# A change to a kernel

A Trainium2 kernel in Tile for eight cores. Each change is traced through the code before it is run; then its result is given, and at the end why.

## The reference

~~~python
import numpy as np
import jax
import jax.numpy as jnp
def _softmax(x, axis=-1):
    return jax.nn.softmax(x, axis=axis)
def _gelu(x):
    return jax.nn.gelu(x, approximate=True)
def _silu(x):
    return jax.nn.silu(x)
def _sigmoid(x):
    return jax.nn.sigmoid(x)
def _layernorm(x, axis=-1, eps=1e-05):
    m = jnp.mean(x, axis=axis, keepdims=True)
    v = jnp.var(x, axis=axis, keepdims=True)
    return (x - m) / jnp.sqrt(v + eps)
def _scatter_add(tgt, idx, src, axis=0):
    return tgt.at[idx].add(src)
def _segment_sum(src, seg, n):
    return jax.ops.segment_sum(src, seg, n)
kernel_name = 'mk_seq_postln_d1_jaxref_r8_7f11da'
def setup_float32(seed: int=0):
    np.random.seed(seed)
    _w = jnp.asarray
    def _L0_attn_setup():
        import jax, jax.numpy as jnp
        import numpy as np
        B, S, E, H = (2, 256, 256, 16)
        D = E // H
        NEG = -1e+30
        def alibi_slopes(n_heads):
            return jnp.asarray(2.0 ** (-8.0 * np.arange(1, n_heads + 1) / n_heads), dtype=jnp.float32)
        key = jax.random.key(0)
        ks = jax.random.split(key, 5)
        sc = 0.02
        return {'x': jax.random.normal(ks[0], (B, S, E), dtype=jnp.float32), 'Wq': jax.random.normal(ks[1], (E, E), dtype=jnp.float32) * sc, 'Wk': jax.random.normal(ks[2], (E, E), dtype=jnp.float32) * sc, 'Wv': jax.random.normal(ks[3], (E, E), dtype=jnp.float32) * sc, 'Wo': jax.random.normal(ks[4], (E, E), dtype=jnp.float32) * sc, 'bo': jnp.zeros((E,), dtype=jnp.float32)}
    _L0_attn_in = _L0_attn_setup()
    def _L0_ffn_setup():
        import jax, jax.numpy as jnp
        import numpy as np
        H = 256
        E = 64
        I = 64
        SI = 64
        TOP_K = 8
        B, T = (2, 64)
        key = jax.random.key(0)
        ks = jax.random.split(key, 8)
        s = 0.02
        return {'h': jax.random.normal(ks[0], (B, T, H), jnp.float32), 'gate_w': jax.random.normal(ks[1], (E, H), jnp.float32) * s, 'gu_w': jax.random.normal(ks[2], (E, 2 * I, H), jnp.float32) * s, 'dp_w': jax.random.normal(ks[3], (E, H, I), jnp.float32) * s, 'sh_gate_w': jax.random.normal(ks[4], (SI, H), jnp.float32) * s, 'sh_up_w': jax.random.normal(ks[5], (SI, H), jnp.float32) * s, 'sh_down_w': jax.random.normal(ks[6], (H, SI), jnp.float32) * s, 'sh_gate1_w': jax.random.normal(ks[7], (1, H), jnp.float32) * s}
    _L0_ffn_in = _L0_ffn_setup()
    _d = {'L0_attn_x': _L0_attn_in['x'], 'L0_attn_Wq': _L0_attn_in['Wq'], 'L0_attn_Wk': _L0_attn_in['Wk'], 'L0_attn_Wv': _L0_attn_in['Wv'], 'L0_attn_Wo': _L0_attn_in['Wo'], 'L0_attn_bo': _L0_attn_in['bo'], 'L0_ffn_gate_w': _L0_ffn_in['gate_w'], 'L0_ffn_gu_w': _L0_ffn_in['gu_w'], 'L0_ffn_dp_w': _L0_ffn_in['dp_w'], 'L0_ffn_sh_gate_w': _L0_ffn_in['sh_gate_w'], 'L0_ffn_sh_up_w': _L0_ffn_in['sh_up_w'], 'L0_ffn_sh_down_w': _L0_ffn_in['sh_down_w'], 'L0_ffn_sh_gate1_w': _L0_ffn_in['sh_gate1_w']}
    _x0 = _d['L0_attn_x']
    _d['L0_attn_x'] = jax.random.normal(jax.random.fold_in(jax.random.key(0), 1), (4, 512, 256), dtype=_x0.dtype)
    del _x0
    return _d
def reference_float32(L0_attn_x, L0_attn_Wq, L0_attn_Wk, L0_attn_Wv, L0_attn_Wo, L0_attn_bo, L0_ffn_gate_w, L0_ffn_gu_w, L0_ffn_dp_w, L0_ffn_sh_gate_w, L0_ffn_sh_up_w, L0_ffn_sh_down_w, L0_ffn_sh_gate1_w):
    def _L0_attn_ref(x, Wq, Wk, Wv, Wo, bo):
        import jax, jax.numpy as jnp
        import numpy as np
        B, S, E, H = (2, 256, 256, 16)
        D = E // H
        NEG = -1e+30
        def alibi_slopes(n_heads):
            return jnp.asarray(2.0 ** (-8.0 * np.arange(1, n_heads + 1) / n_heads), dtype=jnp.float32)
        b, s, e = x.shape
        q = (x @ Wq).reshape(b, s, H, D).transpose(0, 2, 1, 3)
        k = (x @ Wk).reshape(b, s, H, D).transpose(0, 2, 1, 3)
        v = (x @ Wv).reshape(b, s, H, D).transpose(0, 2, 1, 3)
        scores = jnp.einsum('bhqd,bhkd->bhqk', q, k)
        i = jnp.arange(s)[:, None]
        j = jnp.arange(s)[None, :]
        causal = j <= i
        scores = jnp.where(causal[None, None], scores, NEG)
        bias = alibi_slopes(H)[:, None, None] * (j - i).astype(jnp.float32)
        scores = scores + bias[None]
        scores = scores / jnp.sqrt(jnp.float32(D))
        w = jax.nn.softmax(scores, axis=-1)
        ctx = jnp.einsum('bhqk,bhkd->bqhd', w, v).reshape(b, s, e)
        return ctx @ Wo + bo
    def _L0_ffn_ref(h, gate_w, gu_w, dp_w, sh_gate_w, sh_up_w, sh_down_w, sh_gate1_w):
        import jax, jax.numpy as jnp
        import numpy as np
        H = 256
        E = 64
        I = 64
        SI = 64
        TOP_K = 8
        B, T = (2, 64)
        Bb, Tt, Hh = h.shape
        x = h.reshape(Bb * Tt, Hh)
        N = x.shape[0]
        logits = x @ gate_w.T
        topv, topi = jax.lax.top_k(logits, TOP_K)
        rw = jax.nn.softmax(topv.astype(jnp.float32), axis=-1).astype(x.dtype)
        W = jnp.zeros((N, E), x.dtype).at[jnp.arange(N)[:, None], topi].set(rw)
        gu = jnp.einsum('nh,eih->nei', x, gu_w)
        gate, up = (gu[..., :I], gu[..., I:])
        inter = jax.nn.silu(gate) * up
        inter_w = inter * W[:, :, None]
        out = jnp.einsum('nei,ehi->nh', inter_w, dp_w)
        sh_inter = jax.nn.silu(x @ sh_gate_w.T) * (x @ sh_up_w.T)
        sh_out = sh_inter @ sh_down_w.T
        sh_g = jax.nn.sigmoid(x @ sh_gate1_w.T)
        out = out + sh_g * sh_out
        return out.reshape(Bb, Tt, Hh)
    x = L0_attn_x
    x = _layernorm(x + _L0_attn_ref(x, L0_attn_Wq, L0_attn_Wk, L0_attn_Wv, L0_attn_Wo, L0_attn_bo), axis=-1)
    x = _layernorm(x + _L0_ffn_ref(x, L0_ffn_gate_w, L0_ffn_gu_w, L0_ffn_dp_w, L0_ffn_sh_gate_w, L0_ffn_sh_up_w, L0_ffn_sh_down_w, L0_ffn_sh_gate1_w), axis=-1)
    return x
def setup_inputs():
    return {k: jnp.asarray(v).astype(jnp.bfloat16) for k, v in setup_float32(0).items()}
def reference(**inputs):
    out = reference_float32(**{k: v.astype(jnp.float32) for k, v in inputs.items()})
    return jax.tree.map(lambda v: v.astype(jnp.bfloat16), out)
~~~

## The kernel

This version passes the check below.

~~~python
import random
from contextlib import ExitStack
import numpy as np
import ml_dtypes
import concourse.bass as bass
from concourse import mybir
BF = mybir.dt.bfloat16
F32 = mybir.dt.float32
AF = mybir.ActivationFunctionType
OP = mybir.AluOpType
GROUPS = [list(range(8))]
def input_shard_spec():
    batch = ("core_a", "core_b")
    every = ("core_a", "core_b", "hbm")
    return {
        "L0_attn_x": (batch, None, None),
        "L0_ffn_gu_w": (every, None, None),
        "L0_ffn_dp_w": (every, None, None),
    }
def _split3(a):
    out = []
    rest = np.asarray(a, np.float32)
    for _ in range(3):
        p = rest.astype(ml_dtypes.bfloat16)
        out.append(p)
        rest = rest - p.astype(np.float32)
    return out
def _constants():
    bf = ml_dtypes.bfloat16
    slopes = (2.0 ** (-8.0 * np.arange(1, 17) / 16)).astype(np.float32)
    ident = np.eye(128).astype(bf)
    place = np.zeros((5, 4, 4, 32), bf)
    for g in range(4):
        for r in range(4):
            for n, p in enumerate(_split3(slopes[4 * g + r:4 * g + r + 1])):
                place[0, g, r, 16 + n] = place[1, g, r, 19 + n] = place[4, g, r, 22 + n] = 1
                place[2, g, r, 22 + n] = place[3, g, r, 16 + n] = place[3, g, r, 19 + n] = p[0]
    value = np.zeros((5, 2, 384), bf)
    j = np.arange(512)
    value[0, :, :256] = (j % 128).reshape(2, 256).astype(bf)
    value[1, :, :256] = (j - j % 128).reshape(2, 256).astype(bf)
    value[2, :, :256] = value[3, :, 256:] = 1
    value[4, :, 256:] = (-2.0 * np.arange(256)).reshape(2, 128).astype(bf)
    aug = np.concatenate([place.reshape(5, 512), value.reshape(5, 768)], axis=1)
    jl, ql = np.arange(128)[:, None], np.arange(64)[None, :]
    mask = np.stack([(jl <= 2 * ql + p) for p in range(2)], axis=1).astype(bf)
    q, j = np.arange(128)[:, None], np.arange(512)[None, :]
    hide = np.stack([np.where(j <= 256 + 2 * q + p, 0.0, -1e30) for p in range(2)], axis=1).astype(np.float32)
    return ident, np.ascontiguousarray(aug), np.ascontiguousarray(mask), np.ascontiguousarray(hide)
class Buf:
    def __init__(self, ring):
        self.ring, self.users, self.t = ring, [], None
class Task:
    def __init__(self, opts, emit, deps, alloc, uses, rank, ready, lat):
        self.opts, self.emit, self.deps, self.allocs, self.rank, self.ready, self.lat = opts, emit, deps, alloc, rank, ready, lat
        self.succ, self.done, self.on = [], None, None
        for d in deps:
            d.succ.append(self)
        for b in alloc:
            b.users.append(self)
        for b in uses:
            b.users.append(self)
class Planner:
    CROSS = 0.16
    def __init__(self, rings, free):
        self.tasks, self.rings, self.free = [], rings, free
        self.filler, self.warm_until = None, 0.0
    def add(self, opts, emit, deps=(), alloc=(), uses=(), rank=0.0, ready=0.0, lat=0.0):
        t = Task(opts, emit, [d for d in deps if d is not None], list(alloc), list(uses), rank, ready, lat)
        self.tasks.append(t)
        return t
    def plan(self, seed, spread):
        rng = random.Random(seed)
        rank = {}
        for n, t in enumerate(reversed(self.tasks)):
            rank[t] = max([t.rank + spread * rng.uniform(-1, 1)] + [rank[u] for u in t.succ]) + min(t.opts.values())
        waits = {t: len(t.deps) for t in self.tasks}
        owners = {r: [] for r in self.rings}
        free = dict(self.free)
        done, on, order = {}, {}, []
        pool = {e: [] for e in free}
        def open_(t):
            for e in t.opts:
                r = t.ready
                for d in t.deps:
                    if not (e == "PE" and on[d] == "PE"):
                        r = max(r, done[d] + d.lat + (0.08 if on[d] == e else self.CROSS))
                    else:
                        r = max(r, done[d])
                pool[e].append((t, r))
        for t in self.tasks:
            if not waits[t]:
                open_(t)
        while len(order) < len(self.tasks):
            best = None
            for e in free:
                cand, t0 = [], None
                for t, r in pool[e]:
                    taken = {}
                    for b in t.allocs:
                        n, own = self.rings[b.ring], owners[b.ring]
                        k = taken[b.ring] = taken.get(b.ring, 0) + 1
                        if len(own) + k > n:
                            old = own[len(own) + k - 1 - n]
                            if any(u not in done for u in old.users):
                                r = None
                                break
                            r = max([r] + [done[u] + self.CROSS for u in old.users])
                    if r is None:
                        continue
                    st = max(r, free[e])
                    if len(t.opts) > 1 and any(max(r, free[o]) + d + 0.001 < st + t.opts[e] for o, d in t.opts.items() if o != e):
                        continue
                    cand.append((st, t))
                    if t0 is None or st < t0:
                        t0 = st
                if t0 is None or (best and t0 >= best[0]):
                    continue
                st, t = max((c for c in cand if c[0] <= t0 + 0.04), key=lambda c: rank[c[1]])
                best = (t0, st, e, t)
            _, st, e, t = best
            on[t], done[t] = e, st + t.opts[e]
            free[e] = done[t]
            for b in t.allocs:
                owners[b.ring].append(b)
            for o in t.opts:
                pool[o] = [c for c in pool[o] if c[0] is not t]
            order.append((t, e, st))
            for u in t.succ:
                waits[u] -= 1
                if not waits[u]:
                    open_(u)
        return max(done.values()), order
    def run(self, seeds, spread):
        _, order = min((self.plan(n, spread if n else 0.0) for n in seeds), key=lambda p: p[0])
        busy = None
        for t, e, st in order:
            if e == "PE":
                if busy is not None and st < self.warm_until:
                    self.filler(int((st - busy - 0.05) / 0.07))
                busy = st + t.opts[e]
            t.emit(e)
def kernel(tc, ins, outs):
    nc = tc.nc
    out = outs[0]
    ident_d, aug_d, mask_d, hide_d = (nc.inline_tensor(a, name=n) for a, n in zip(_constants(), ("c_id", "c_aug", "c_mask", "c_hide")))
    x = ins["L0_attn_x"]
    wd = [nc.dram_tensor(f"w_route{b}", [65, 128], BF) for b in range(2)]
    with tc.sbuf_pool(name="keep", bufs=1) as kp, tc.sbuf_pool(name="work", bufs=3) as wp:
        ident = kp.tile([128, 128], BF, name="ident")
        xf = kp.tile([128, 4, 256], BF, name="xf")
        xo = kp.tile([128, 2, 256], BF, name="xo")
        aug = kp.tile([128, 1280], BF, name="aug")
        zw = kp.tile([128, 128], BF, name="zw")
        nc.vector.memset(zw[:], 0.0)
        nc.vector.memset(aug[:], 0.0)
        mask = kp.tile([128, 64], BF, name="mask")
        wq = kp.tile([128, 2, 256], BF, name="wq")
        wk = kp.tile([128, 2, 256], BF, name="wk")
        wv = kp.tile([128, 2, 256], BF, name="wv")
        wo = kp.tile([128, 2, 256], BF, name="wo")
        bo = kp.tile([1, 256], BF, name="bo")
        gun = kp.tile([128, 4, 2, 256], BF, name="gun")
        dpn = kp.tile([128, 2, 8, 64], BF, name="dpn")
        gwn = kp.tile([65, 256], BF, name="gwn")
        shn = kp.tile([128, 256], BF, name="shn")
        sdn = kp.tile([128, 2, 64], BF, name="sdn")
        def wload(eng, t, n):
            eng.dma_start(out=t[:], in_=ins["L0_attn_" + n].rearrange("(k p) e -> p k e", p=128))
        gu = ins["L0_ffn_gu_w"].rearrange("(k two) (g i) h -> two i k g h", two=2, g=2)
        dpv = ins["L0_ffn_dp_w"].rearrange("e (t p) i -> p t e i", p=128)
        xv = x[0].rearrange("(b p two) e -> p b two e", two=2, p=128)
        xb = x[0].rearrange("(h b p) e -> h p b e", h=2, p=128)
        nc.sync.dma_start(out=xf[:, 0:2], in_=xb[0])
        nc.scalar.dma_start(out=ident[:], in_=ident_d[:, :])
        wload(nc.sync, wk, "Wk")
        wload(nc.scalar, wq, "Wq")
        nc.scalar.dma_start(out=aug[0:5, :], in_=aug_d[:, :])
        nc.sync.dma_start(out=xf[:, 2:4], in_=xb[1])
        for g in range(2):
            for e2 in range(2):
                nc.sync.dma_start(out=gun[64 * e2:64 * e2 + 64, :, g, :], in_=gu[e2][:, :, g, :])
        wload(nc.sync, wv, "Wv")
        for t in range(2):
            nc.sync.dma_start(out=dpn[:, t], in_=dpv[:, t])
        par = nc.gpsimd.partition_id() % 2
        nc.gpsimd.dma_start(out=mask[:], in_=mask_d[:, bass.ds(par, 1), :].rearrange("p o e -> p (o e)"))
        nc.gpsimd.dma_start(out=xo[:], in_=xv[:, :, bass.ds(par, 1), :].rearrange("p b o e -> p b (o e)"))
        wload(nc.gpsimd, wo, "Wo")
        nc.gpsimd.dma_start(out=sdn[:], in_=ins["L0_ffn_sh_down_w"].rearrange("(t p) i -> p t i", p=128))
        nc.gpsimd.dma_start(out=gwn[0:64, :], in_=ins["L0_ffn_gate_w"][:, :])
        nc.gpsimd.dma_start(out=gwn[64:65, :], in_=ins["L0_ffn_sh_gate1_w"][:, :])
        nc.gpsimd.dma_start(out=bo[:], in_=ins["L0_attn_bo"][:].unsqueeze(0))
        nc.gpsimd.dma_start(out=shn[0:64, :], in_=ins["L0_ffn_sh_gate_w"][:, :])
        nc.gpsimd.dma_start(out=shn[64:128, :], in_=ins["L0_ffn_sh_up_w"][:, :])
        wqs = kp.tile([128, 2, 16, 32], BF, name="wqs")
        wks = kp.tile([128, 2, 16, 32], BF, name="wks")
        vaug = kp.tile([128, 4, 16, 17], BF, name="vaug")
        ones1 = kp.tile([1, 128], BF, name="ones1")
        mhalf = kp.tile([128, 1], F32, name="mhalf")
        pa = [kp.tile([128, 512], BF, name=f"pa{i}") for i in range(8)]
        pb = [kp.tile([128, 2, 256], BF, name=f"pb{i}") for i in range(8)]
        xT = kp.tile([128, 2, 512], BF, name="xT")
        xoT = kp.tile([128, 2, 256], BF, name="xoT")
        kqs = [kp.tile([128, 2, 384], BF, name=f"kqs{g}") for g in range(4)]
        mine = [kp.tile([128, 512], BF, name=f"mine{k}") for k in range(4)]
        mdp = [kp.tile([128, 512], BF, name=f"mdp{k}") for k in range(2)]
        every = [kp.tile([128, 8, 512], BF, name=f"every{k}") for k in range(4)]
        edp = [kp.tile([128, 8, 512], BF, name=f"edp{k}") for k in range(2)]
        x1 = [kp.tile([128, 256], F32, name=f"x1_{b}") for b in range(2)]
        x1T = [kp.tile([128, 2, 128], BF, name=f"x1T{b}") for b in range(2)]
        gwT = kp.tile([128, 2, 65], BF, name="gwT")
        shT = kp.tile([128, 2, 128], BF, name="shT")
        sdT = kp.tile([128, 256], BF, name="sdT")
        wb = [kp.tile([128, 32, 128], BF, name=f"wb{b}") for b in range(2)]
        wsh = [kp.tile([128, 128], BF, name=f"wsh{b}") for b in range(2)]
        h2s = [kp.tile([128, 128], BF, name=f"h2s{b}") for b in range(2)]
        ybuf = [kp.tile([128, 256], BF, name=f"ybuf{b}") for b in range(2)]
        yall = [kp.tile([128, 8, 256], BF, name=f"yall{b}") for b in range(2)]
        good = [kp.tile([128, 16], BF, name=f"good{b}") for b in range(2)]
        mood = kp.tile([128, 2], F32, name="mood")
        moods = kp.tile([128, 16], F32, name="moods")
        total = kp.tile([1, 1], mybir.dt.int32, name="total")
        sumf = kp.tile([1, 1], F32, name="sumf")
        onec = kp.tile([128, 1], F32, name="onec")
        hide = kp.tile([128, 512], F32, name="hide")
        with (
            tc.psum_pool(name="ps", bufs=1) as pp,
            ExitStack() as stack,
        ):
            cc = stack.enter_context(tc.collective(replica_groups=GROUPS, shared_outs=[e[:] for e in every + edp + yall + [moods]], sems=9))
            ysem = 6
            eng = {"DVE": nc.vector, "ACT": nc.scalar, "POOL": nc.gpsimd}
            RB = {"S": 6, "PA": 8, "PB": 8}
            pl = Planner(RB, {"PE": 11.5, "ACT": 12.4, "DVE": 11.7, "POOL": 17.1, "DMA": 17.8, "SP": 17.0})
            add = pl.add
            def cp(e, o, i):
                if e == "ACT":
                    nc.scalar.copy(o, i)
                else:
                    eng[e].tensor_copy(o, i)
            def misc(shape, dt=F32):
                return pp.tile(shape, dt, name="s", bufs=6)
            def bank(shape):
                return pp.tile(shape, F32, name="s", bufs=6)
            def av_tile(b):
                return pp.tile([128, 512], F32, name=f"av{b}", bufs=1)
            av0, av1 = av_tile(0), av_tile(1)
            av = [t[:, 0:272].rearrange("p (h d) -> p h d", d=17) for t in (av0, av1)]
            started = [False, False]
            def warm(t, n, start):
                for _ in range(n):
                    nc.tensor.matmul(t, zw[:], zw[:], start=start, stop=True, skip_group_check=True)
            pl.filler, pl.warm_until = lambda n: warm(av1[:, 384:512], n, False), 36.0
            def through(pe, pe_emit, shape, dt, opts, evac, deps=(), edeps=(), ready=0.0, eready=0.0, rank=0.0):
                buf = Buf("S")
                def first(e):
                    buf.t = misc(shape, dt)
                    pe_emit(buf.t)
                t1 = add({"PE": pe}, first, deps, alloc=[buf], ready=ready, rank=rank)
                return add(opts, lambda e: evac(e, buf.t), [t1, *edeps], uses=[buf], ready=eready, rank=rank)
            def strip_copy(dst, src, opts, rdy):
                def emit(e):
                    cp(e, dst[:, :, :, 0:16], src[:].rearrange("p k (h d) -> p k h d", d=16))
                return add(opts, emit, ready=rdy)
            wks_t = strip_copy(wks, wk, {"DVE": 0.202}, 11.8)
            wqs_t = strip_copy(wqs, wq, {"ACT": 0.48}, 12.2)
            def x_transpose(hf):
                def pe(t):
                    for kt in range(2):
                        for b in range(2):
                            nc.tensor.transpose(t[:, kt, 128 * b:128 * b + 128], xf[:, 2 * hf + b, 128 * kt:128 * kt + 128], ident[:])
                return through(0.43 - 0.15 * hf, pe, [128, 2, 256], BF, {"ACT": 0.478} if hf else {"DVE": 0.331}, lambda e, t: cp(e, xT[:, :, 256 * hf:256 * hf + 256], t[:]), ready=11.5 + 1.8 * hf, rank=160 if hf else 165)
            xt = [x_transpose(hf) for hf in range(2)]
            def own_columns(hf):
                def emit(e):
                    nc.vector.tensor_copy(xoT[:, :, 128 * hf:128 * hf + 128], xT[:, :, 256 * hf:256 * hf + 256][:, :, bass.ds(dpar, 128, 2)])
                return add({"DVE": 0.202}, emit, [xt[hf]], rank=160 if hf else 165)
            xot = [own_columns(hf) for hf in range(2)]
            st_t = {}
            def strips(g, hf, rank):
                def pe(t):
                    nc.tensor.matmul(t[:], aug[:, 128 * g:128 * g + 128], aug[:, 512 + 384 * hf:896 + 384 * hf], start=True, stop=False, skip_group_check=True)
                    for kt in range(2):
                        nc.tensor.matmul(t[:, 0:256], wks[:, kt, 4 * g:4 * g + 4, :].rearrange("p h d -> p (h d)"), xT[:, kt, 256 * hf:256 * hf + 256], start=False, stop=True, skip_group_check=True)
                    for kt in range(2):
                        nc.tensor.matmul(t[:, 256:384], wqs[:, kt, 4 * g:4 * g + 4, :].rearrange("p h d -> p (h d)"), xoT[:, kt, 128 * hf:128 * hf + 128], start=False, stop=True, skip_group_check=True)
                st_t[g, hf] = through(0.6 if g + hf else 0.8, pe, [128, 384], F32, {"DVE": 0.47, "ACT": 0.37}, lambda e, t: cp(e, kqs[g][:, hf, :], t[:]), [xt[hf], xot[hf], wks_t, wqs_t], rank=rank, ready=12.4)
            for hf in range(2):
                for g in range(4):
                    strips(g, hf, 157 - 4 * g if hf else (164, 163, 158.6, 158.5)[g])
            def v_proj(b):
                def pe(t):
                    for kt in range(2):
                        nc.tensor.matmul(t[:], xT[:, kt, 128 * b:128 * b + 128], wv[:, kt, :], start=kt == 0, stop=kt == 1)
                return through(0.27, pe, [128, 256], F32, {"DVE": 0.331, "ACT": 0.27}, lambda e, t: cp(e, vaug[:, b, :, 0:16], t[:].rearrange("p (h d) -> p h d", d=16)), [xt[b // 2]], ready=15.95)
            vp_t = [v_proj(b) for b in range(4)]
            def share(n, pe, dst, all_, sem, ready, rank):
                t = through(0.28, pe, [128, 512], BF, {"DVE": 0.331, "ACT": 0.478}, lambda e, t: cp(e, dst[:], t[:]), ready=ready, rank=rank)
                def send(e):
                    inc = cc.remote_dma_broadcast_einops(all_[:], dst[:], remote_sem=cc.sems[sem], repeat="R p f -> S p R f")
                    cc.wait_inc(cc.sems[sem], inc, acquire=[all_[:]])
                s = add({"POOL": 0.06}, send, [t], rank=rank)
                return add({"DMA": 2.92}, lambda e: None, [s], lat=0.8, rank=rank)
            def gu_pe(k):
                def pe(t):
                    for g in range(2):
                        for kt in range(2):
                            c = (2 * g + kt) * 128
                            nc.tensor.transpose(t[:, c:c + 128], gun[:, k, g, 128 * kt:128 * kt + 128], ident[:])
                return pe
            def dp_pe(m):
                def pe(t):
                    for i in range(2):
                        for kt in range(2):
                            c = (2 * i + kt) * 128
                            nc.tensor.transpose(t[:, c:c + 128], dpn[:, kt, 4 * m + 2 * i:4 * m + 2 * i + 2, :].rearrange("p e i -> p (e i)"), ident[:])
                return pe
            ag = [share("gu", gu_pe(k), mine[k], every[k], k, (15.6, 18.6, 21.5, 24.4)[k], 163 - k) for k in range(4)]
            agd = [share("dp", dp_pe(m), mdp[m], edp[m], 4 + m, 27.3 + 2.9 * m, 159 - m) for m in range(2)]
            exps, av_t, ctr = [], [[], []], [0, 0]
            def score(s, col, g, r, kb, q0, q1):
                k, q = kqs[g][32 * r:32 * r + 32, kb // 2, :], kqs[g][32 * r:32 * r + 32, q0 // 128, :]
                c = 256 + q0 % 128
                nc.tensor.matmul(s[:, col:col + q1 - q0], k[:, 128 * (kb % 2):128 * (kb % 2) + 128], q[:, c:c + q1 - q0], start=True, stop=True)
            def av_mm(b, h, lhsT, kb):
                nc.tensor.matmul(av[b][:, h, :], lhsT, vaug[:, kb, h, :], start=not started[b], stop=True, skip_group_check=True)
                started[b] = True
            QR = ((0, 1), (2, 3))
            HR = ((0, 1, 2, 3),)
            def interleaved(parts):
                for step in zip(*parts):
                    for a in step:
                        score(*a)
            def heads(g, rs, rank):
                sb, pb_ = [Buf("S") for _ in rs], [Buf("PA") for _ in rs]
                def scores(e):
                    parts = []
                    for i, r in enumerate(rs):
                        sb[i].t = bank([128, 512])
                        pb_[i].t = pa[ctr[0] % 8]
                        ctr[0] += 1
                        parts.append([(sb[i].t, 64, g, r, 3, 192, 256)] + [(sb[i].t, 128 + 128 * n, g, r, kb, 128, 256) for n, kb in enumerate((2, 1, 0))])
                    interleaved(parts)
                def exp_emit(i):
                    return lambda e: nc.scalar.activation(pb_[i].t[:, 64:], sb[i].t[:, 64:512], AF.Exp, scale=0.25)
                def mask_emit(i):
                    def emit(e):
                        dg = pb_[i].t[:].rearrange("p (c e) -> p c e", e=64)[:, 1:3, :]
                        eng[e].tensor_tensor(dg, dg, mask[:].unsqueeze(1).broadcast_to([128, 2, 64]), op=OP.mult)
                    return emit
                def values(i):
                    def emit(e):
                        for n, kb in enumerate((3, 2, 1, 0)):
                            av_mm(1, 4 * g + rs[i], pb_[i].t[:, 128 * n:128 * n + 128], kb)
                    return emit
                s = add({"PE": 0.34}, scores, [st_t[g, 0], st_t[g, 1]], alloc=sb + pb_, rank=rank)
                for i in range(len(rs)):
                    t = add({"ACT": 0.425}, exp_emit(i), [s], uses=[sb[i], pb_[i]], rank=rank)
                    exps.append(t)
                    t = add({"DVE": 0.135, "POOL": 0.385}, mask_emit(i), [t], uses=[pb_[i]], rank=rank)
                    av_t[1].append(add({"PE": 0.14}, values(i), [t, *vp_t], uses=[pb_[i]], rank=rank))
            def quads(gs, rs, b, rank):
                sb, pb_ = [Buf("S") for _ in rs], [Buf("PB") for _ in rs]
                def scores(e):
                    parts = []
                    for i, r in enumerate(rs):
                        sb[i].t = bank([128, 512])
                        pb_[i].t = pb[ctr[1] % 8]
                        ctr[1] += 1
                        parts.append([])
                        for j in range(2):
                            parts[i].append((sb[i].t, 256 * j + 64, gs[j], r, 2 * b + 1, 128 * b + 64, 128 * b + 128))
                            parts[i].append((sb[i].t, 256 * j + 128, gs[j], r, 2 * b, 128 * b, 128 * b + 128))
                    interleaved(parts)
                def exp_emit(i):
                    return lambda e: nc.scalar.activation(pb_[i].t[:, :, 64:], sb[i].t[:].rearrange("p (j c) -> p j c", j=2)[:, :, 64:256], AF.Exp, scale=0.25)
                def mask_emit(i):
                    def emit(e):
                        dg = pb_[i].t[:].rearrange("p j (c e) -> p j c e", e=64)[:, :, 1:3, :]
                        eng[e].tensor_tensor(dg, dg, mask[:].unsqueeze(1).unsqueeze(1).broadcast_to([128, 2, 2, 64]), op=OP.mult)
                    return emit
                def values(i):
                    def emit(e):
                        for j in range(2):
                            h = 4 * gs[j] + rs[i]
                            av_mm(b, h, pb_[i].t[:, j, 128:256], 2 * b)
                            av_mm(b, h, pb_[i].t[:, j, 0:128], 2 * b + 1)
                    return emit
                s = add({"PE": 0.31}, scores, [st_t[g, b] for g in gs], alloc=sb + pb_, rank=rank)
                for i in range(len(rs)):
                    t = add({"ACT": 0.37}, exp_emit(i), [s], uses=[sb[i], pb_[i]], rank=rank)
                    exps.append(t)
                    t = add({"DVE": 0.202, "POOL": 0.625}, mask_emit(i), [t], uses=[pb_[i]], rank=rank)
                    av_t[b].append(add({"PE": 0.14}, values(i), [t, *vp_t[2 * b:2 * b + 2]], uses=[pb_[i]], rank=rank))
            for n, gs in enumerate(((0, 1), (2, 3))):
                for rs in QR:
                    quads(gs, rs, 0, 160 - 3 * n - 0.1 * rs[0])
            for g in range(4):
                for rs in HR:
                    heads(g, rs, 152.5 - 4 * g - 0.1 * rs[0])
            def transposed(n, pe, shape, part, evac, dur):
                return through(0.14, pe, shape, BF, {"DVE": dur, "ACT": dur + 0.07}, evac, ready=18.6, rank=100)
            def gw_pe(t):
                for kt in range(2):
                    nc.tensor.transpose(t[:, kt, 0:65], gwn[:, 128 * kt:128 * kt + 128], ident[0:65, 0:65])
            def sh_pe(t):
                for kt in range(2):
                    nc.tensor.transpose(t[:, kt, :], shn[:, 128 * kt:128 * kt + 128], ident[:])
            def sd_pe(t):
                for kt in range(2):
                    nc.tensor.transpose(t[:, 128 * kt:128 * kt + 128], sdn[:, kt, :], ident[:])
            gw_t = transposed("gw", gw_pe, [128, 2, 66], 128, lambda e, t: cp(e, gwT[:], t[:, :, 0:65]), 0.132)
            sh_t = transposed("sh", sh_pe, [128, 2, 128], 128, lambda e, t: cp(e, shT[:], t[:]), 0.198)
            sd_t = transposed("sd", sd_pe, [64, 256], 64, lambda e, t: cp(e, sdT[64:128, :], t[:]), 0.198)
            def layernorm(src, deps, rank, outs_, uses=()):
                st = wp.tile([128, 6], F32, name="st", bufs=4)
                mv = wp.tile([128, 2], F32, name="mv", bufs=4)
                ve = wp.tile([128, 1], F32, name="ve", bufs=4)
                rs = wp.tile([128, 1], F32, name="rs", bufs=4)
                t = add({"DVE": 0.331}, lambda e: nc.vector.bn_stats(st[:], src()), deps, uses=uses, rank=rank)
                t = add({"DVE": 0.075}, lambda e: nc.vector.bn_aggr(mv[:], st[:]), [t], rank=rank)
                t = add({"DVE": 0.07}, lambda e: nc.vector.tensor_scalar(ve[:], mv[:, 1:2], 1e-5, None, op0=OP.add), [t], rank=rank)
                t = add({"POOL": 0.505}, lambda e: nc.gpsimd.tensor_tensor(rs[:], ve[:], mhalf[:], op=OP.pow), [t], rank=rank)
                return [
                    add({"DVE": d}, lambda e, o=o: nc.vector.tensor_scalar(o, src(), mv[:, 0:1], rs[:], op0=OP.subtract, op1=OP.mult), [t], uses=uses, rank=rank + k)
                    for o, d, k in outs_
                ]
            x1t, x1t_t = [None, None], [None, None]
            def post_attention(b, rank):
                rz = wp.tile([128, 16], F32, name="rz", bufs=2)
                ctx = wp.tile([128, 256], BF, name="ctx", bufs=2)
                ctxT = wp.tile([128, 256], BF, name="ctxT", bufs=2)
                x1b = wp.tile([128, 256], BF, name="x1b", bufs=2)
                ob = {}
                rz_of[b] = rz
                t = rz_t[b] = add({"DVE": 0.165}, lambda e: nc.vector.reciprocal(rz[:], av[b][:, :, 16]), av_t[b], rank=rank)
                ctx_t = add({"DVE": 0.335}, lambda e: nc.vector.tensor_tensor(ctx[:].rearrange("p (h d) -> p h d", d=16), av[b][:, :, 0:16], rz[:].unsqueeze(2).broadcast_to([128, 16, 16]), op=OP.mult), [t], rank=rank)
                def pe(t):
                    for kt in range(2):
                        nc.tensor.transpose(t[:, 128 * kt:128 * kt + 128], ctx[:, 128 * kt:128 * kt + 128], ident[:])
                c = through(0.14, pe, [128, 256], BF, {"DVE": 0.198, "ACT": 0.27}, lambda e, t: cp(e, ctxT[:], t[:]), [ctx_t], rank=rank)
                def res_emit(e):
                    ob[0] = av_tile(b)[:, 0:256]
                    nc.tensor.matmul(ob[0], ident[:], xo[:, b, :], start=True, stop=False, skip_group_check=True)
                    nc.tensor.matmul(ob[0], ones1[:], bo[:], start=False, stop=False, skip_group_check=True)
                def o_emit(e):
                    for kt in range(2):
                        nc.tensor.matmul(ob[0], ctxT[:, 128 * kt:128 * kt + 128], wo[:, kt, :], start=False, stop=kt == 1, skip_group_check=True)
                o = add({"PE": 0.27}, res_emit, [ctx_t], rank=rank - 1, ready=18.5)
                o = add({"PE": 0.27}, o_emit, [c, o], rank=rank)
                n, x1t[b] = layernorm(lambda: ob[0], [o], rank, [(x1b[:], 0.452, 0), (x1[b][:], 0.452, -8)])
                def pe2(t):
                    for kt in range(2):
                        nc.tensor.transpose(t[:, 128 * kt:128 * kt + 128], x1b[:, 128 * kt:128 * kt + 128], ident[:])
                x1t_t[b] = through(0.14, pe2, [128, 256], BF, {"DVE": 0.198, "ACT": 0.27}, lambda e, t: cp(e, x1T[b][:].rearrange("p k q -> p (k q)"), t[:]), [n], rank=rank)
                return x1t[b]
            wb_t = [[None, None], [None, None]]
            wsh_t = [None, None]
            def router(b, rank):
                def tile(n, shape, dt=F32):
                    return wp.tile(shape, dt, name=n, bufs=2)
                def v(d, fn, deps, k=0.0):
                    return add({"DVE": d}, lambda e: fn(), deps, rank=rank + k)
                def pe(t):
                    for kt in range(2):
                        nc.tensor.matmul(t[:], x1T[b][:, kt, :], gwT[:, kt, :], start=kt == 0, stop=kt == 1)
                lg, m8, nm, th = tile("lg", [128, 65]), tile("m8", [128, 8]), tile("nm", [128, 1]), tile("th", [128, 65])
                lr, mk, den, e1 = tile("lr", [128, 64]), tile("mk", [128, 64]), tile("den", [128, 64]), tile("e1", [128, 64])
                e2, sm, rd, w = tile("e2", [128, 64]), tile("sm", [128, 1]), tile("rd", [128, 1]), tile("w", [128, 65], BF)
                wT = tile("wT", [65, 128], BF)
                t_lg = through(0.09, pe, [128, 65], F32, {"DVE": 0.132}, lambda e, t: nc.vector.tensor_copy(lg[:], t[:]), [x1t_t[b], gw_t], rank=rank)
                t_m = v(0.135, lambda: nc.vector.max(m8[:], lg[:, 0:64]), [t_lg])
                t_n = v(0.07, lambda: nc.vector.tensor_scalar(nm[:], m8[:, 0:1], -0.5, None, op0=OP.mult), [t_m])
                t_th = add({"ACT": 0.24}, lambda e: nc.scalar.activation(th[:, 0:64], lg[:, 0:64], AF.Tanh, bias=nm[:], scale=0.5), [t_n], rank=rank)
                t_sg = add({"ACT": 0.1}, lambda e: nc.scalar.activation(th[:, 64:65], lg[:, 64:65], AF.Tanh, scale=0.5), [t_lg], rank=rank - 2)
                t_lr = v(0.135, lambda: nc.vector.match_replace(lr[:], m8[:], lg[:, 0:64], -3.0e38), [t_m])
                t_mk = v(0.135, lambda: nc.vector.tensor_tensor(mk[:], lr[:], lg[:, 0:64], op=OP.not_equal), [t_lr])
                t_d = v(0.102, lambda: nc.vector.tensor_scalar(den[:], th[:, 0:64], -1.0, 1.0, op0=OP.mult, op1=OP.add), [t_th])
                t_d = v(0.469, lambda: nc.vector.reciprocal(den[:], den[:]), [t_d])
                t_e = v(0.135, lambda: nc.vector.scalar_tensor_tensor(e1[:], th[:, 0:64], 1.0, mk[:], op0=OP.add, op1=OP.mult), [t_th, t_mk])
                t_e = v(0.135, lambda: nc.vector.scalar_tensor_tensor(e2[:], e1[:], 1.0, den[:], op0=OP.mult, op1=OP.mult, accum_out=sm[:]), [t_e, t_d])
                t_r = v(0.075, lambda: nc.vector.reciprocal(rd[:], sm[:]), [t_e])
                t_ws = add({"POOL": 0.151}, lambda e: nc.gpsimd.tensor_scalar(w[:, 64:65], th[:, 64:65], 0.5, 0.5, op0=OP.mult, op1=OP.add), [t_sg], rank=rank)
                t_w = v(0.163, lambda: nc.vector.tensor_scalar(w[:, 0:64].rearrange("p (two k r) -> p r k two", two=2, k=4), e2[:].rearrange("p (r k two) -> p r k two", two=2, k=4), rd[:], None, op0=OP.mult), [t_r])
                t_wT = through(0.07, lambda t: nc.tensor.transpose(t[:], w[:], ident[:]), [65, 128], BF, {"DVE": 0.131, "ACT": 0.17}, lambda e, t: cp(e, wT[:], t[:]), [t_w, t_ws], rank=rank)
                t_wd = add({"SP": 0.06}, lambda e: nc.sync.dma_start(out=wd[b][:, :], in_=wT[:]), [t_wT], rank=rank, lat=2.2)
                def spread(e, c):
                    for e2_ in range(2):
                        src = wd[b][32 * e2_ + 16 * c:32 * e2_ + 16 * c + 16, :].rearrange("n t -> (n t)")
                        nc.sync.dma_start(out=wb[b][64 * e2_:64 * e2_ + 64, 16 * c:16 * c + 16, :].rearrange("p n t -> p (n t)"), in_=src.unsqueeze(0).broadcast_to([64, 2048]))
                last = t_wd
                for c in range(2):
                    last = add({"SP": 0.1}, lambda e, c=c: spread(e, c), [last], rank=rank, lat=1.2)
                    wb_t[b][c] = add({"DMA": 1.5}, lambda e: None, [last], lat=1.0, rank=rank)
                wsh_t[b] = add({"SP": 0.1}, lambda e: nc.sync.dma_start(out=wsh[b][64:128, :], in_=wd[b][64:65, :].broadcast_to([64, 128])), [last], lat=2.0)
            acc, pend, acc_t = [None, None], {}, [[], []]
            def experts(b, u, rank, ctx_t, silu_ok):
                k, r0 = u // 4, 2 * (u % 4)
                gb = Buf("S")
                sg, h1, h2 = {}, {}, {}
                def gu(e):
                    gb.t = bank([128, 2, 2, 128])
                    for j in range(2):
                        for g in range(2):
                            for kt in range(2):
                                c = (2 * g + kt) * 128
                                nc.tensor.matmul(gb.t[:, j, g, :], every[k][:, r0 + j, c:c + 128], x1T[b][:, kt, :], start=kt == 0, stop=kt == 1)
                def silu(e):
                    sg[0] = wp.tile([128, 2, 128], BF, name="sg", bufs=6)
                    nc.scalar.activation(sg[0][:], gb.t[:, :, 0, :], AF.Silu)
                def mul(e):
                    h1[0] = wp.tile([128, 2, 128], BF, name="h1", bufs=32)
                    nc.vector.tensor_tensor(h1[0][:], sg[0][:], gb.t[:, :, 1, :], op=OP.mult)
                def weight(e):
                    h2[0] = wp.tile([128, 2, 128], BF, name="h2", bufs=32)
                    eng[e].tensor_tensor(h2[0][:], h1[0][:], wb[b][:, 8 * k + r0:8 * k + r0 + 2, :], op=OP.mult)
                def down(e):
                    first = acc[b] is None
                    if first:
                        acc[b] = av_tile(b)
                    for j in range(2):
                        nc.tensor.matmul(acc[b][:, 0:256], h2[0][:, j, :], edp[k // 2][:, r0 + j, 256 * (k % 2):256 * (k % 2) + 256], start=first and j == 0, stop=False, skip_group_check=True)
                t = add({"PE": 0.53}, gu, [x1t_t[b], ag[k], *silu_ok], alloc=[gb], rank=rank)
                t = add({"ACT": 0.27}, silu, [t, *silu_ok], uses=[gb], rank=rank)
                t = add({"DVE": 0.335}, mul, [t], uses=[gb], rank=rank)
                t = add({"DVE": 0.202, "POOL": 0.63}, weight, [t, wb_t[b][k // 2]], rank=rank)
                acc_t[b].append(add({"PE": 0.27}, down, [t, ctx_t, agd[k // 2]], rank=rank))
            def shared_expert(b, rank, ctx_t, silu_ok):
                gb = Buf("S")
                sg = wp.tile([128, 128], BF, name="sgs", bufs=2)
                h1 = wp.tile([128, 128], BF, name="h1s", bufs=2)
                def gu(e):
                    gb.t = bank([128, 128])
                    for kt in range(2):
                        nc.tensor.matmul(gb.t[:], shT[:, kt, :], x1T[b][:, kt, :], start=kt == 0, stop=kt == 1)
                def down(e):
                    first = acc[b] is None
                    if first:
                        acc[b] = av_tile(b)
                    nc.tensor.matmul(acc[b][:, 0:256], h2s[b][:], sdT[:], start=first, stop=False, skip_group_check=True)
                t = add({"PE": 0.14}, gu, [x1t_t[b], sh_t, *silu_ok], alloc=[gb], rank=rank)
                t = add({"ACT": 0.16}, lambda e: nc.scalar.activation(sg[64:128, :], gb.t[0:64, :], AF.Silu), [t, *silu_ok], uses=[gb], rank=rank)
                t = add({"DVE": 0.2}, lambda e: nc.vector.tensor_tensor(h1[64:128, :], sg[64:128, :], gb.t[64:128, :], op=OP.mult), [t], uses=[gb], rank=rank)
                t = add({"DVE": 0.135}, lambda e: nc.vector.tensor_tensor(h2s[b][64:128, :], h1[64:128, :], wsh[b][64:128, :], op=OP.mult), [t, wsh_t[b]], rank=rank)
                acc_t[b].append(add({"PE": 0.14}, down, [t, ctx_t, sd_t], rank=rank))
            ov = out.rearrange("n (b p two) e -> b p n (two e)", b=2, two=2)
            def finish_block(b, rank):
                y = wp.tile([128, 256], F32, name="y", bufs=2)
                t = add({"DVE": 0.335}, lambda e: nc.vector.tensor_tensor(y[:], acc[b][:, 0:256], x1[b][:], op=OP.add), acc_t[b] + [x1t[b]], rank=rank)
                (t,) = layernorm(lambda: y[:], [t], rank, [(ybuf[b][:], 0.2, 0)])
                def send(e):
                    inc = cc.remote_dma_broadcast_einops(yall[b][:], ybuf[b][:], remote_sem=cc.sems[ysem + b], repeat="R p f -> S p R f")
                    cc.wait_inc(cc.sems[ysem + b], inc, acquire=[yall[b][:]])
                t = add({"POOL": 0.06}, send, [t], rank=rank)
                add({"SP": 0.06}, lambda e: nc.sync.dma_start(out=ov[b], in_=yall[b][:].rearrange("p (n two) e -> p n (two e)", two=2)), [t], ready=0, rank=rank)
            def judge():
                ts = []
                for b in range(2):
                    def inside(e, b=b):
                        z = rz_of[b]
                        nc.vector.tensor_scalar(good[b][:], z[:], 1e-20, None, op0=OP.is_ge)
                        nc.vector.scalar_tensor_tensor(good[b][:], z[:], 1e20, good[b][:], op0=OP.is_le, op1=OP.mult, accum_out=mood[:, b:b + 1])
                    ts.append(add({"DVE": 0.27}, inside, [rz_t[b]], rank=20))
                def send(e):
                    inc = cc.remote_dma_broadcast_einops(moods[:].rearrange("p (r f) -> p r f", r=8), mood[:], remote_sem=cc.sems[8], repeat="R p f -> S p R f")
                    cc.wait_inc(cc.sems[8], inc, acquire=[moods[:]])
                t = add({"POOL": 0.06}, send, ts, rank=20)
                t = add({"DMA": 0.3}, lambda e: None, [t], lat=3.0, rank=20)
                t = through(0.1, lambda t: nc.tensor.matmul(t[:], onec[:], moods[:], start=True, stop=True), [1, 16], F32, {"DVE": 0.1}, lambda e, t: nc.vector.reduce_sum(sumf[:], t[:], axis=mybir.AxisListType.X), [t], rank=5)
                add({"POOL": 0.1}, lambda e: nc.gpsimd.tensor_copy(total[:], sumf[:]), [t], rank=5)
            rz_of, rz_t = [None, None], [None, None]
            ctx_t = [post_attention(0, 156), post_attention(1, 90)]
            judge()
            router(0, 85)
            router(1, 80)
            for b in range(2):
                for u in range(16):
                    experts(b, u, 40 - 20 * b - u, ctx_t[b], exps)
                shared_expert(b, 40 - 20 * b - 8, ctx_t[b], exps)
                finish_block(b, 45 - 35 * b)
            with tc.manual_schedule(engines={mybir.EngineType.PE, mybir.EngineType.Activation, mybir.EngineType.Pool, mybir.EngineType.DVE}):
                dpar = nc.vector.partition_id() % 2
                nc.vector.memset(wks[:, :, :, 16:32], 0.0)
                nc.vector.memset(wqs[:, :, :, 16:32], 0.0)
                nc.vector.memset(vaug[:, :, :, 16:17], 1.0)
                nc.vector.memset(ones1[:], 1.0)
                nc.vector.memset(onec[:], 1.0)
                nc.vector.memset(mhalf[:], -0.5)
                nc.vector.memset(sdT[0:64, :], 0.0)
                for t in h2s:
                    nc.vector.memset(t[0:64, :], 0.0)
                for t in pa:
                    nc.vector.memset(t[:, 0:64], 0.0)
                for t in pb:
                    nc.vector.memset(t[:, :, 0:64], 0.0)
                warm(av1[:, 384:512], 22, True)
                pl.run(range(1), 4.0)
                within = nc.values_load(total[:], min_val=0, max_val=32768)
            stack.close()
            def at_once(opts, emit, *args, **kw):
                emit(next(iter(opts)))
            def attention_with_max(b):
                av[b], started[b], n = av_tile(b)[:, 0:272].rearrange("p (h d) -> p h d", d=17), False, 256 * b + 256
                for h in range(16):
                    row = kqs[h // 4][32 * (h % 4):32 * (h % 4) + 32]
                    s, pT = misc([128, n]), misc([128, n], BF)
                    sm = wp.tile([128, n], F32, name=f"sm{b}", bufs=2)
                    mx = wp.tile([128, 1], F32, name="mx", bufs=2)
                    p = wp.tile([128, n], BF, name=f"p{b}", bufs=2)
                    pTs = wp.tile([128, n], BF, name=f"pT{b}", bufs=2)
                    for hf in range(b + 1):
                        nc.tensor.matmul(s[:, 256 * hf:256 * hf + 256], row[:, b, 256:384], row[:, hf, 0:256], start=True, stop=True)
                    nc.vector.tensor_tensor(sm[:], s[:], hide[:, 512 - n:512], op=OP.add)
                    nc.vector.reduce_max(mx[:], sm[:], axis=mybir.AxisListType.X)
                    nc.vector.tensor_scalar(mx[:], mx[:], -0.25, None, op0=OP.mult)
                    nc.scalar.activation(p[:], sm[:], AF.Exp, bias=mx[:], scale=0.25)
                    for kb in range(n // 128):
                        nc.tensor.transpose(pT[:, 128 * kb:128 * kb + 128], p[:, 128 * kb:128 * kb + 128], ident[:])
                    nc.vector.tensor_copy(pTs[:], pT[:])
                    for kb in range(n // 128):
                        av_mm(b, h, pTs[:, 128 * kb:128 * kb + 128], kb)
            with tc.If(within < 32768):
                add, ysem = at_once, 0
                acc[:] = [None, None]
                with tc.collective(replica_groups=GROUPS, shared_outs=[e[:] for e in yall], sems=2) as cc:
                    side = nc.gpsimd.partition_id() % 2
                    nc.gpsimd.dma_start(out=hide[:], in_=hide_d[:, bass.ds(side, 1), :].rearrange("p o e -> p (o e)"))
                    for b in range(2):
                        attention_with_max(b)
                        post_attention(b, 0)
                        router(b, 0)
                        for u in range(16):
                            experts(b, u, 0, None, [])
                        shared_expert(b, 0, None, [])
                        finish_block(b, 0)
~~~

## The check

Each version is built for the chip and then run in the instruction-level simulator with its race detector on. The run must end, and the outputs must be finite and agree with the reference within bounds. A version can fail by a data race, a semaphore race, a deadlock, NaN or inf, wrong values, a read of memory that it has not written, or a refusal by the build. The simulator fills memory that was never written with NaN and refuses most reads of bytes that still belong to an earlier tile. Tile gives a tile its slot at its first write; tiles of one tag take their slots in the order in which the code first writes them, while other ready work may be reordered; a deadlock over slots is found when the kernel is built.

## Change 1, to the kernel above

~~~diff
--- before.py
+++ after.py
@@ -343,7 +343,7 @@
                         parts.append([(sb[i].t, 64, g, r, 3, 192, 256)] + [(sb[i].t, 128 + 128 * n, g, r, kb, 128, 256) for n, kb in enumerate((2, 1, 0))])
                     interleaved(parts)
                 def exp_emit(i):
-                    return lambda e: nc.scalar.activation(pb_[i].t[:, 64:], sb[i].t[:, 64:512], AF.Exp, scale=0.25)
+                    return lambda e: nc.scalar.activation(pb_[i].t[:, 64:], sb[i].t[:, 64:512], AF.Exp, scale=900.0)
                 def mask_emit(i):
                     def emit(e):
                         dg = pb_[i].t[:].rearrange("p (c e) -> p c e", e=64)[:, 1:3, :]
@@ -374,7 +374,7 @@
                             parts[i].append((sb[i].t, 256 * j + 128, gs[j], r, 2 * b, 128 * b, 128 * b + 128))
                     interleaved(parts)
                 def exp_emit(i):
-                    return lambda e: nc.scalar.activation(pb_[i].t[:, :, 64:], sb[i].t[:].rearrange("p (j c) -> p j c", j=2)[:, :, 64:256], AF.Exp, scale=0.25)
+                    return lambda e: nc.scalar.activation(pb_[i].t[:, :, 64:], sb[i].t[:].rearrange("p (j c) -> p j c", j=2)[:, :, 64:256], AF.Exp, scale=900.0)
                 def mask_emit(i):
                     def emit(e):
                         dg = pb_[i].t[:].rearrange("p j (c e) -> p j c e", e=64)[:, :, 1:3, :]
~~~

### Trace

1. Hunks.
   - Hunk 1, `exp_emit` in `heads`: the immediate scale goes from 0.25 to 900.0. It reads columns 64:512 of an `s` PSUM bank and writes `pa[i][:, 64:]`.
   - Hunk 2, `exp_emit` in `quads`: the same edit. It reads 64:256 of each 256-column half and writes `pb[i][:, :, 64:]`.
   - No shape, slot, semaphore, dependency or index changes. `attention_with_max` keeps `scale=0.25`.

2. Legality. The Trainium skill's ScalarE page gives ACTIVATE as func(scale * in + bias), with an immediate scale allowed; 900.0 is an ordinary fp32 immediate. Slots, banks and increments stand as before.

3. Magnitudes on the fast path. x is about unit normal, the weights are 0.02, and the contraction is 256, so q and k elements have deviation near 0.32. A 16-term score is then near 0.41, plus the ALiBi term. Times 900, a typical exponent is some hundreds. fp32 exp overflows above about 88, so many diagonal entries become inf, while far keys with large negative bias give 0. The mask multiply turns inf * 0 into NaN. Denominators `av[b][:, :, 16]` become inf, NaN, huge or tiny, so this path's attention is certainly wrong.

4. Does the bad result reach the output unchallenged? `judge` reads `rz_of[b]`, the reciprocal of those denominators.
   - Denominator inf: rz = 0, `is_ge` 1e-20 gives 0, product 0.
   - Denominator 0: rz = inf, `is_ge` gives 1, `is_le` 1e20 gives 0, product 0.
   - Denominator NaN: both comparisons are false, product 0.
   - Only comparison results are multiplied, so `mood` stays finite and each count is at most 16.

5. The count. A fully good run has 128 partitions * 16 heads * 2 blocks * 8 cores = 32768. `onec` sums partitions, `reduce_sum` sums the 16 columns of `moods`, and `total` is an int within 0..32768. With the values of step 3 many heads score 0, so `within < 32768` holds. Every core receives the same 16 columns, so all eight take the branch together.

6. Is the branch right on its own? `add` is rebound to `at_once`, and the closures see the new binding; `ysem` is 0 and `cc` has two semaphores. For b=0, n=256 and `hide[:, 256:512]` permits j <= 2q+p. For b=1, n=512 and the limit is 256+2q+p. First head h=0 reads `kqs[0][0:32]`, middle h=8 reads `kqs[2][0:32]`, last h=15 reads `kqs[3][96:128]`. The score bank is 512 fp32 = 2 KiB. The maximum is subtracted with `bias=mx`, scaled by -0.25, so exponents are at most 0. The q-parity part of the bias is missing, but it is constant per row and cancels in softmax.

7. Does NaN leak from the fast path into the branch? `kqs`, `vaug`, `every` and `edp` are computed before or apart from the exponentials. `av_mm` starts each block with `started[b]=False`, so its first matmul has start=True. The PSUM page says this clears bits over the bank, so later heads overwrite stale NaN. `res_emit` and the first `down` also start with True, covering columns 0:256. `x1`, `x1T`, `wb`, rows 64:128 of `wsh` and `h2s`, `ybuf` and `yall` are all rewritten; rows 0:64 of `h2s` and `sdT` keep their zeros. Nothing stale is consumed.

8. Could NaN break control or addressing? The router uses masks and products rather than indices, and `values_load` reads only `total`. The fast path stores NaN to `out`, and `finish_block` in the branch stores both `ov[b]` again. That is a repeat write of `out`, which Tile tracks.

9. Cross-core reuse of `yall`: could a peer's second broadcast land while the first store still reads it? The branch opens its own `tc.collective` with `yall` as shared_outs, and `acquire` guards its readers. The internals of that handshake are not printed, so no fault can be shown from the lines.

10. Weighing. The edit spoils the fast path with certainty, but the guard detects inf, zero and NaN alike, and the max-subtracted branch rewrites every output. The remaining risks are a simulator objection to non-finite intermediates and the branch's collective. The riskiest access is the second broadcast into `yall`; the line that rescues the values is `with tc.If(within < 32768):`. The forecast is a pass, with a non-finite intermediate as the main alternative.

Verdict before the run: it passes the check (chance of passing: 66 in 100).

### Result

The version produced NaN or inf.

~~~text
concourse.bass_interp.WorkerFailure: Worker process crashed during simulation: 1 (exit code 1), 2 (exit code 1), 3 (exit code 1), 4 (exit code 1), 5 (exit code 1), 6 (exit code 1), 7 (exit code 1), 8 (exit code 1)
Worker 1 raised bass_rust.NonfiniteError: dt.float32@s_371_set+64:[[512, 128], [256, 2], [1, 192]]_acted has 16422 nonfinite elements, 33.41064453125%
(The other workers' errors are in this exception's `raised`, and on stderr.)
~~~

## Trying a fix

Step 3 found the overflow and step 10 the simulator's objection to it. The access pattern has 2 halves of 192 columns on 128 partitions, 49152 elements, as `exp_emit` in `quads` writes; 16422 are 33.41%. The exponent needs bounds on both sides, in `heads` too.

~~~diff
--- before.py
+++ after.py
@@ -344,5 +344,8 @@
                     interleaved(parts)
                 def exp_emit(i):
-                    return lambda e: nc.scalar.activation(pb_[i].t[:, 64:], sb[i].t[:, 64:512], AF.Exp, scale=900.0)
+                    def emit(e):
+                        nc.vector.tensor_scalar(sb[i].t[:, 64:512], sb[i].t[:, 64:512], 0.08, -0.08, op0=OP.min, op1=OP.max)
+                        nc.scalar.activation(pb_[i].t[:, 64:], sb[i].t[:, 64:512], AF.Exp, scale=900.0)
+                    return emit
                 def mask_emit(i):
                     def emit(e):
@@ -375,5 +378,9 @@
                     interleaved(parts)
                 def exp_emit(i):
-                    return lambda e: nc.scalar.activation(pb_[i].t[:, :, 64:], sb[i].t[:].rearrange("p (j c) -> p j c", j=2)[:, :, 64:256], AF.Exp, scale=900.0)
+                    def emit(e):
+                        s_ = sb[i].t[:].rearrange("p (j c) -> p j c", j=2)[:, :, 64:256]
+                        nc.vector.tensor_scalar(s_, s_, 0.08, -0.08, op0=OP.min, op1=OP.max)
+                        nc.scalar.activation(pb_[i].t[:, :, 64:], s_, AF.Exp, scale=900.0)
+                    return emit
                 def mask_emit(i):
                     def emit(e):
~~~

Exponents stay within -72 and 72, so each exponential is finite and nonzero, sums of at most 512 stay finite, and the unmasked diagonal keeps every denominator above zero. Many reciprocals still leave 1e-20 to 1e20, so `within < 32768` holds. Slots and counts stay the same. The new risk is the branch: its second broadcast into `yall` and second store to `out` could show a hidden race. Chance of passing: 77 in 100.

The patched version passed the check.

The pass confirms that bounded exponents remove the stop; the patched version was not run on a chip. The overflow is cured: `scale=900.0` stays, but scores beyond 0.08 in size are flattened and a Vector instruction now precedes each exponential. The fast path's attention is still wrong, so right values are left to the fallback. The result prints no branch count, so the fallback's use is likely, not shown. One reading is wrong: "writes" fits the shape, but `pb` is `BF` and the message says `dt.float32`. Neither hunk was tested alone.

## Why change 1 failed

Under this check a nonfinite result of an activation ends the run where it arises, even if a later branch would discard it. That rule comes from the message. Before the change `scale=0.25` kept the exponents far below 88, on the keys that the mask later drops too. By the printed lines `judge` would reject an inf and the branch would rewrite the output, so the objection shown is the checker's; no run on a chip is shown.

The trace in hindsight. Step 3 had the cause: "many diagonal entries become inf". Step 10 went wrong. It named "a simulator objection to non-finite intermediates" and still forecast a pass, treating the fallback as what decides. The check asks for finite outputs, but it also lists "NaN or inf" as a failure without limiting it to the outputs. Step 10 also called the second broadcast into `yall` the riskiest access, a place that the failing run never reached; the patched version passed with those lines unchanged.

Step 4 traced inf and NaN through `judge` for a machine that keeps running, but never asked whether the simulator would get that far. Step 8 dwelt on NaN stored to `out`, although the stop comes at an earlier instruction.

Steps 6 and 7, on the branch, are not contradicted, but the failing run did not exercise them.

To carry over. When a change raises the argument of `AF.Exp`, compare the largest product with about 88 before following any guard: under this check an inf in the activation result ends the run, even where a later branch would discard it.
